# A change to a kernel

A Trainium2 kernel in raw Bass. Each change is traced through the code before it is run; then its result is given, and at the end why.

## The inputs

From the reference program:

~~~python
kernel_name = 'mk_decoder_postln_d1_seqx_r8_a140e9'
~~~

The reference program's inputs, by name, type and shape:

~~~text
x: float32 [32, 100, 128]
ctx_1024: float32 [32, 1444, 128]
L0_attn_W_r: float32 [128, 128]
L0_attn_b_r: float32 [128]
L0_attn_W_k: float32 [128, 128]
L0_attn_b_k: float32 [128]
L0_attn_W_v: float32 [128, 128]
L0_attn_b_v: float32 [128]
L0_attn_W_g: float32 [128, 128]
L0_attn_b_g: float32 [128]
L0_attn_W_o: float32 [128, 128]
L0_attn_b_o: float32 [128]
L0_attn_decay: float32 [16, 1, 1]
L0_attn_eta: float32 [16, 1, 1]
L0_attn_time_mix_r: float32 [1, 1, 128]
L0_attn_time_mix_k: float32 [1, 1, 128]
L0_attn_time_mix_v: float32 [1, 1, 128]
L0_attn_time_mix_g: float32 [1, 1, 128]
L0_attn_gn_weight: float32 [128]
L0_attn_gn_bias: float32 [128]
L0_xattn_Wq: float32 [128, 128]
L0_xattn_bq: float32 [128]
L0_xattn_Wk: float32 [128, 128]
L0_xattn_bk: float32 [128]
L0_xattn_Wv: float32 [128, 128]
L0_xattn_bv: float32 [128]
L0_xattn_Wo: float32 [128, 128]
L0_xattn_bo: float32 [128]
L0_ffn_gate_w: float32 [8, 128]
L0_ffn_gate_b: float32 [8]
L0_ffn_w1: float32 [8, 128, 128]
L0_ffn_b1: float32 [8, 128]
L0_ffn_w2: float32 [8, 128, 128]
L0_ffn_b2: float32 [8, 128]
L0_ffn_w3: float32 [8, 128, 128]
L0_ffn_b3: float32 [8, 128]
~~~

## The kernel

This version passes the check below. Parts that the changes do not touch are left out, as marked.

~~~python
from contextlib import ExitStack
import concourse.bass as bass
from concourse import mybir
F32 = mybir.dt.float32
BF16 = mybir.dt.bfloat16
I32 = mybir.dt.int32
U32 = mybir.dt.uint32
ALU = mybir.AluOpType
ACT = mybir.ActivationFunctionType
AX = mybir.AxisListType
RMAX = bass.bass_isa.ReduceOp.max
B, T, C = 32, 100, 128
H, D = 16, 8
S = 1444
E = 8
G = 4
NG = B // G
GT = G * T
Q4 = 4
NQ = H // Q4
KT = (S + 127) // 128
LAST = S - (KT - 1) * 128
PAIRS = H // 2
ARENA = 42000
SLOTS = 6
K_PART = (0, 0, 0, 1, 1, 2)
Q_PART = (0, 1, 2, 0, 1, 0)
ROWS = SLOTS * 16
UNITS = 2
UC = 4 * 2 * T
KC = (482, 482, 480)
NU = KT * UNITS
SS = 3
MAXN = (D ** 0.5) * 2.0
SCORE_BOUND = 64.0
UNROLL = 4
STEPS = 6
CHORES = ((1, "k0"), (5, "k1"), (9, "k2"), (17, "bound"), (19, "sums"), (21, "attn"), (23, "out"))
SPREADS = ((11, "v0"), (12, "v1"), (13, "v2"))
NCH = len(CHORES)
CHORE = {name: i for i, (_, name) in enumerate(CHORES)}
def rows_of(t):
    return LAST if t == KT - 1 else 128
def build(nc, xT, xn, ctxT, Wrkvg, brkvg, mix, WoT, vec_c, bias_t, dec_in, eta_in,
          Wq, Wk, Wv, Wxo, gate_wT, gate_b, dec_all_in, headsel_in, w1, w2, w3, b12, b3, ident_in, iota_in, out):
    with ExitStack() as ctx:
        def sb(name, shape, dt=F32):
            return ctx.enter_context(nc.sbuf_tensor(name, shape, dt))
        def sem(name):
            return ctx.enter_context(nc.semaphore(name))
        v_d = nc.dram_tensor("v_d", (B, 128, KT * C), F32).ap()
        rkv_d = nc.dram_tensor("rkv_d", (B, T, 3 * C), F32).ap()
        wkv_d = nc.dram_tensor("wkv_d", (B, T, C), F32).ap()
        qparts_d = nc.dram_tensor("qparts_d", (3, C, B * T), BF16).ap()
        kparts_d = nc.dram_tensor("kparts_d", (2, 3, C, S), BF16).ap()
        ident = sb("ident", [128, 128])
        iota = sb("iota", [128, E])
        w_now = sb("w_now", [C, 4, C])
        w_prev = sb("w_prev", [C, 4, C])
        mix_s = sb("mix_s", [C, 4])
        mixc_s = sb("mixc_s", [C, 4])
        wo_s = sb("wo_s", [C, C])
        vecc = sb("vecc", [C, 4])
        bias_s = sb("bias_s", [T, 4, C])
        dec = sb("dec", [128, Q4])
        root_eta = sb("root_eta", [T, 2 * H])
        wq_s = sb("wq_s", [C, C])
        wk_s = sb("wk_s", [C, C])
        wv_s = sb("wv_s", [C, C])
        wxo_s = sb("wxo_s", [C, C])
        gw_s = sb("gw_s", [C, E])
        gb_s = sb("gb_s", [T, E])
        eps_s = sb("eps_s", [128, 1])
        x1 = sb("x1", [T, B + 1, C])
        dec_all = sb("dec_all", [1, 2, H])
        clip_test = sb("clip_test", [1, 4, H])
        flags = sb("flags", [1, 4], I32)
        headsel = sb("headsel", [C, H])
        qabs = sb("qabs", [C, B + 2])
        kabs = sb("kabs", [C, 2])
        kbound = sb("kbound", [C, 1])
        gate = sb("gate", [T, B, C])
        arena = sb("arena", [128, ARENA])
        def view(off, n, dt=F32, rows=128):
            v = arena[0:rows, off:off + n]
            if dt != F32:
                v = v.bitcast(dt)
            return v
        at = [0]
        def carve(n):
            o = at[0]
            at[0] += n
            assert at[0] <= ARENA, at[0]
            return o
        def per_batch(v):
            return v.rearrange("p (b n) -> p b n", b=G)
        rkv = view(carve((T + 1) * 96), (T + 1) * 96).rearrange("p (t n) -> p t n", n=96)
        over_wkv = at[0]
        wkv = view(carve((T + 1) * 32), (T + 1) * 32).rearrange("p (t n) -> p t n", n=32)
        state = [view(carve(256), 256) for _ in range(2)]
        decayed = view(carve(256), 256)
        prod = [view(carve(320), 320).rearrange("p (h i j) -> p h i j", h=4, i=D) for _ in range(2)]
        upd = view(carve(256), 256)
        rprod = view(carve(256), 256)
        small = view(carve(128), 128)
        stage2 = at[0]
        at[0] = over_wkv
        xg = [per_batch(view(carve(G * (T + 1)), G * (T + 1))) for _ in range(2)]
        gsig = per_batch(view(carve(G * C), G * C, rows=T))
        kv_sq = per_batch(view(carve(G * 2 * C), G * 2 * C, rows=T))
        nrm = per_batch(view(carve(G * 2 * H), G * 2 * H, rows=T))
        assert at[0] <= over_wkv + (T + 1) * 32
        at[0] = stage2
        kst0 = carve(PAIRS * S // 2)
        kres = view(carve(KC[0]), KC[0])
        kpart = view(carve(3 * S // 2), 3 * S // 2, dt=BF16).rearrange("p (s n) -> p s n", s=3)
        over_k = at[0]
        ctx_s = [view(carve(S), S) for _ in range(2)]
        qst = [view(carve(PAIRS * T), PAIRS * T, dt=BF16, rows=ROWS).rearrange(
            "p (h e t) -> p h e t", h=PAIRS, e=2) for _ in range(2)]
        over_vst1 = at[0] + KT * 256
        vst = [view(carve(KT * 256), KT * 256).rearrange("p (k h n) -> p k h n", k=KT, h=PAIRS) for _ in range(2)]
        over_pexp = at[0]
        pexp = [view(carve(UC), UC) for _ in range(SS)]
        vbuf = [view(carve(KT * C), KT * C) for _ in range(2)]
        over_acc = at[0]
        acc_s = view(carve(4 * T), 4 * T)
        rden = view(carve(H), H, rows=T)
        attn = view(carve(C), C, rows=T).rearrange("p (h d) -> p h d", h=H)
        attnT = view(carve(T), T)
        at[0] = kst0
        rkv_nat = [per_batch(view(carve(G * 3 * C), G * 3 * C, rows=T)) for _ in range(2)]
        nat = [per_batch(view(carve(G * 512), G * 512, rows=T)) for _ in range(2)]
        assert at[0] <= over_k
        b_rkvg = view(over_pexp, 4 * C, rows=T)
        wrkvg = view(over_acc, 4 * C).rearrange("p (w n) -> p w n", w=4)
        dk = view(over_vst1, (T + 1) * 32).rearrange("p (t n) -> p t n", n=32)
        kk = view(over_acc, T * Q4).rearrange("p (t h) -> p t h", h=Q4)
        assert over_vst1 + (T + 1) * 32 <= over_pexp + UC
        at[0] = 0
        natw = [per_batch(view(carve(G * C), G * C, rows=T)) for _ in range(2)]
        xin = [per_batch(view(carve(G * C), G * C, rows=T)) for _ in range(2)]
        osum = [per_batch(view(carve(G * C), G * C, rows=T)) for _ in range(2)]
        attT = [view(carve(GT), GT) for _ in range(2)]
        x1T = [view(carve(GT), GT) for _ in range(2)]
        qpart = [view(carve(3 * GT // 2), 3 * GT // 2, dt=BF16).rearrange("p (s n) -> p s n", s=3) for _ in range(2)]
        qres = view(carve(GT), GT)
        bst = view(carve(64), 64)
        assert at[0] <= over_wkv
        at[0] = 0
        kst = [view(o, PAIRS * S // 2, dt=BF16, rows=ROWS).rearrange("p (h n) -> p h n", h=PAIRS)
               for o in (kst0, carve(PAIRS * S // 2))]
        dif = [view(carve(UC), UC) for _ in range(2)]
        rmax = view(carve(2 * UC), 2 * UC)
        amax = view(carve(2 * UC), 2 * UC)
        wexp = [view(carve(E * C), E * C).rearrange("p (e n) -> p e n", e=E) for _ in range(3)]
        b12_s = view(carve(2 * E), 2 * E).rearrange("p (l e) -> p l e", l=2)
        b3_s = view(carve(C), C, rows=E)
        assert at[0] <= stage2
        at[0] = stage2
        x2, fin, pr, cw = ([view(carve(G * k), G * k, rows=T).rearrange("p (b n) -> p b n", b=G) for _ in range(2)]
                           for k in (C, C, E, E))
        x2T, h1, h2 = ([view(carve(GT), GT) for _ in range(2)] for _ in range(3))
        cwT = [view(carve(GT), GT, rows=E) for _ in range(2)]
        lg, top, topf, oh = (view(carve(G * E), G * E, rows=T).rearrange("p (b e) -> p b e", b=G) for _ in range(4))
        topi = view(carve(G * 8), G * 8, rows=T, dt=U32).rearrange("p (b e) -> p b e", b=G)
        sm3 = view(carve(128), 128, rows=T)
        ps = ctx.enter_context(nc.psum_tensor("ps", [128, 8, 512], F32))
        wrkvg_in = sem("wrkvg_in")
        consts_in = sem("consts_in")
        experts_in = sem("experts_in")
        mixed_w = sem("mixed_w")
        xg_zero = sem("xg_zero")
        xg_in = [sem(f"xg_in{i}") for i in range(2)]
        proj_done = sem("proj_done")
        bias_done = sem("bias_done")
        sig_done = sem("sig_done")
        gated = sem("gated")
        kv_squared = sem("kv_squared")
        norm2_ready = sem("norm2_ready")
        norm_ready = sem("norm_ready")
        rkv_ready = sem("rkv_ready")
        rkv_out = [sem(f"rkv_out{i}") for i in range(2)]
        rkv_in = sem("rkv_in")
        chain = sem("chain")
        step_ss = sem("step_ss")
        step_n = sem("step_n")
        recur = sem("recur")
        act_recur = sem("act_recur")
        rprod_ready = sem("rprod_ready")
        dk_ready = sem("dk_ready")
        vbuf_set = sem("vbuf_set")
        v_posted = sem("v_posted")
        v_copied = sem("v_copied")
        v_out = [sem(f"v_out{i}") for i in range(2)]
        v_in = [sem(f"v_in{i}") for i in range(2)]
        v_spread = sem("v_spread")
        clip_sig = sem("clip_sig")
        clip_flag = sem("clip_flag")
        wkv_ready = sem("wkv_ready")
        wkv_out = [sem(f"wkv_out{i}") for i in range(2)]
        var_ready = sem("var_ready")
        std_ready = sem("std_ready")
        natw_in = [sem(f"natw_in{i}") for i in range(2)]
        wkvT_posted = sem("wkvT_posted")
        attT_ready = sem("attT_ready")
        o_posted = sem("o_posted")
        x_added = sem("x_added")
        x1_ready = sem("x1_ready")
        x1T_posted = sem("x1T_posted")
        x1T_ready = sem("x1T_ready")
        q_posted = sem("q_posted")
        q_high = sem("q_high")
        qpart_ready = sem("qpart_ready")
        q_out = [sem(f"q_out{i}") for i in range(2)]
        ctx_in = [sem(f"ctx_in{i}") for i in range(2)]
        kpart_ready = sem("kpart_ready")
        kpart_out = [sem(f"kpart_out{i}") for i in range(3)]
        kst_in = [sem(f"kst_in{i}") for i in range(2)]
        chore_posted = sem("chore_posted")
        chore_taken = sem("chore_taken")
        score1 = sem("score1")
        score1_read = sem("score1_read")
        rmax_ready = sem("rmax_ready")
        amax_ready = sem("amax_ready")
        scored = sem("scored")
        dif_ready = sem("dif_ready")
        exp_done = sem("exp_done")
        pv_done = sem("pv_done")
        pool_set = sem("pool_set")
        vst_set = sem("vst_set")
        acc_copied = sem("acc_copied")
        kbound_ready = sem("kbound_ready")
        flag_ready = sem("flag_ready")
        x2_ready = sem("x2_ready")
# ... lines 236 to 251 left out
        PRE, POST = 0, 64
        PRO = 8
# ... lines 254 to 259 left out
        def passed(eng):
            eng.sem_inc(waits_passed, 1)
        def chained(eng, sm, base):
            n = [0]
            def link(ins):
                n[0] += 1
                ins.then_inc(sm, 1)
                eng.wait_ge(sm, base + n[0])
            return link, n
        N_STEP = 13
        @block.sync
        def _(sp):
            def load_x(g):
                sp.dma_start(xg[g % 2][:, :, 1:T + 1], xT[:, g * G:(g + 1) * G, :]).then_inc(xg_in[g % 2], 16)
            def load_ctx(b, u):
                sp.dma_start(ctx_s[u][:, :], ctxT[bass.ds(b, 1)].rearrange("o c n -> (o c) n")
                             ).then_inc(ctx_in[u], 16)
# ... lines 277 to 286 left out
            def redistribute(g):
                sp.wait_ge(rkv_out[g % 2], 16 * (g // 2) + 32)
                for q in range(NQ):
                    sp.dma_start(rkv[32 * q + g * G:32 * q + g * G + G, 0:T, :].rearrange("p t (w n) -> p t w n", w=3),
                                 rkv_d[g * G:(g + 1) * G].rearrange("b t (w q n) -> q b t w n", w=3, q=NQ)[q]
                                 ).then_inc(rkv_in, 16)
# ... lines 293 to 306 left out
            def store_k(b, u):
                o = 0
                for i, w in enumerate(KC):
                    sp.wait_ge(kpart_ready, b * 3 + i + 1)
                    passed(sp)
                    sp.dma_start(kparts_d[u, :, :, o:o + w].rearrange("s c n -> c s n"), kpart[:, :, o:o + w]
                                 ).then_inc(kpart_out[i], 16)
                    o += w
            def stack_k(b, u):
                for i in range(3):
                    sp.wait_ge(kpart_out[i], 16 * (b + 1))
                    passed(sp)
                for s in range(SLOTS):
                    sp.dma_start(kst[u][16 * s:16 * s + 16, :, :],
                                 kparts_d[u, K_PART[s]].rearrange("(h p) n -> p h n", p=16)).then_inc(kst_in[u], 16)
            def move_q(src, u):
                for s in range(SLOTS):
                    for e in range(2):
                        sp.dma_start(qst[u][16 * s + 8 * e:16 * s + 8 * e + 8, :, e, :],
                                     qparts_d[Q_PART[s], :, bass.ds(src * T, T)].rearrange(
                                         "(h e p) n -> e p h n", e=2, p=8)[e]).then_inc(kst_in[u], 16)
            def load_v(b, u):
                sp.dma_start(vbuf[u][:, :], v_d[bass.ds(b, 1)].rearrange("o p n -> (o p) n")).then_inc(v_in[u], 16)
            def v_moves(b, u, nxt):
                sp.wait_ge(v_posted, b + 1)
                passed(sp)
                load_ctx(nxt, u)
                sp.wait_ge(v_copied, b + 1 + 2)
                passed(sp)
                sp.dma_start(v_d[bass.ds(b, 1)].rearrange("o p n -> (o p) n"), vbuf[u][:, :]).then_inc(v_out[u], 16)
# ... lines 337 to 354 left out
            def load_group(g, u):
                sp.dma_start(natw[u][:, :, :], wkv_d[bass.ds(g * G, G)].rearrange("b t n -> t b n")
                             ).then_inc(natw_in[u], 16)
                sp.dma_start(xin[u][:, :, :], xn[bass.ds(g * G, G)].rearrange("b t n -> t b n")
                             ).then_inc(natw_in[u], 16)
            def store_q(g, u):
                sp.wait_ge(qpart_ready, g + 1)
                passed(sp)
                sp.dma_start(qparts_d[:, :, bass.ds(g * GT, GT)].rearrange("s c n -> c s n"),
                             qpart[u][:, :, :]).then_inc(q_out[u], 16)
            sp.wait_ge(wkv_out[0], 16 * NQ)
            load_group(0, 0)
# ... lines 367 to 371 left out
            def q_out_x_in(g, u):
                store_q(g, u)
                sp.wait_ge(x_added, g + 2)
                passed(sp)
                load_group(g + 3, 1 - u)
# ... lines 377 to 380 left out
            store_q(NG - 3, 1)
            sp.wait_ge(q_out[0], 32)
            move_q(0, 0)
            store_q(NG - 2, 0)
            store_q(NG - 1, 1)
            for u in range(2):
                sp.wait_ge(q_out[u], 16 * (NG // 2 + 1))
            for dst, src in zip(wexp, (w1, w2, w3)):
                sp.dma_start(dst[:, :, :], src.rearrange("e d o -> d e o")).then_inc(experts_in, 16)
# ... lines 390 to 426 left out
            def project_k(u, i):
                o = sum(KC[:i])
                return nc.tensor.matmul(ps[:, 7, 0:KC[i]], wk_s[:], ctx_s[u][:, o:o + KC[i]], start=True, stop=True)
            def project_v(b, u):
                pe.wait_ge(ctx_in[u], 8 * (b - u) + 16)
                pe.wait_ge(v_copied, b + 1)
                for t in range(KT):
                    m = rows_of(t)
                    last = nc.tensor.matmul(ps[0:m, 3 * u + t // 4, t % 4 * C:(t % 4 + 1) * C],
                                            ctx_s[u][:, t * 128:t * 128 + m], wv_s[:], start=True, stop=True)
                last.then_inc(v_posted, 1)
# ... lines 438 to 464 left out
            def output_projection(g, u):
                pe.wait_ge(natw_in[u], 16 * (g - u) + 32)
                for b in range(G):
                    last = nc.tensor.transpose(ps[:, u, b * T:(b + 1) * T], natw[u][:, b, :], ident[0:T, 0:T])
                last.then_inc(wkvT_posted, 1)
                pe.wait_ge(attT_ready, g + 1)
                for b in range(G):
                    last = nc.tensor.matmul(ps[0:T, 2 + u, b * C:(b + 1) * C], attT[u][:, b * T:(b + 1) * T], wo_s[:],
                                            start=True, stop=True)
                last.then_inc(o_posted, 1)
            def q_projection(g, u):
                pe.wait_ge(x1_ready, g + 1)
                for b in range(G):
                    last = nc.tensor.transpose(ps[:, 4 + u, b * T:(b + 1) * T], osum[u][:, b, :], ident[0:T, 0:T])
                last.then_inc(x1T_posted, 1)
                pe.wait_ge(x1T_ready, g + 1)
                nc.tensor.matmul(ps[:, 6 + u, 0:GT], wq_s[:], x1T[u][:, :], start=True, stop=True).then_inc(q_posted, 1)
# ... lines 482 to 489 left out
            def bound():
                return nc.tensor.matmul(ps[0:1, 7, 0:H], kbound[:], headsel[:], start=True, stop=True)
            def sums():
                for s in range(2):
                    for e in range(2):
                        last = nc.tensor.transpose(ps[0:T, 7, s * 256 + e * 112:s * 256 + e * 112 + 128],
                                                   acc_s[:, s * 200 + e * 100:s * 200 + e * 100 + 100], ident[:])
                return last
            def scores(u, n):
                t, slot = n // 2, n % SS
                m = rows_of(t)
                for j in range(4):
                    last = nc.tensor.matmul(ps[0:m, 2 * slot + j // 2, j % 2 * 200:j % 2 * 200 + 200],
                                            kst[u][:, n % 2 * 4 + j, t * 128:t * 128 + m],
                                            qst[u][:, n % 2 * 4 + j, :, :], start=True, stop=True)
                return last
            def pv(u, n, slot, t):
                m, un = rows_of(t), n % 2
                for j in range(4):
                    last = nc.tensor.matmul(ps[32 * j:32 * j + 32, 6, un * 200:un * 200 + 200],
                                            vst[u][0:m, t, un * 4 + j, :],
                                            pexp[slot][0:m, j * 200:j * 200 + 200],
                                            start=(n == 0), stop=(n >= NU - 2), skip_group_check=True)
                return last
            def pv_unit(b, u, n):
                if n == 0:
                    pe.wait_ge(acc_copied, b + 1)
                pe.wait_ge(exp_done, NU * (b + 1) + n + 1)
                if n >= NU - 2:
                    passed(pe)
                pv(u, n, n % SS, n // 2).then_inc(pv_done, 1)
# ... lines 521 to 599 left out
            def transposed(g, u):
                pe.wait_ge(x2_ready, g + 1)
                for b in range(G):
                    last = nc.tensor.transpose(ps[:, 0, b * T:(b + 1) * T], x2[u][:, b, :], ident[0:T, 0:T])
                last.then_inc(x2T_posted, 1)
            def logits(g, u):
                pe.wait_ge(x2T_ready, g + 1)
                for b in range(G):
                    last = nc.tensor.matmul(ps[0:T, 1, b * E:(b + 1) * E], x2T[u][:, b * T:(b + 1) * T], gw_s[:],
                                            start=True, stop=True)
                last.then_inc(logits_posted, 1)
# ... lines 611 to 623 left out
            def layer1(g, u, e):
                pe.wait_ge(h1_ready, g * E + e - 1 + 2)
                nc.tensor.matmul(ps[:, 2 + e % 2, 0:GT], wexp[0][:, e, :], x2T[u][:, :], start=True,
                                 stop=True).then_inc(h1_posted, 1)
            def layer2(g, u, e):
                pe.wait_ge(h1_ready, g * E + e + 1 + 2)
                nc.tensor.matmul(ps[:, 4 + e % 2, 0:GT], wexp[1][:, e, :], h1[e % 2][:, :], start=True,
                                 stop=True).then_inc(h2_posted, 1)
            def layer3(g, u, e):
                pe.wait_ge(h2_ready, g * E + e + 1)
                pe.wait_ge(h3_used, g * E + e - 1 + 2)
                for b in range(G):
                    last = nc.tensor.matmul(ps[0:T, 6 + e % 2, b * C:(b + 1) * C], h2[e % 2][:, b * T:(b + 1) * T],
                                            wexp[2][:, e, :], start=True, stop=True)
                last.then_inc(h3_posted, 1)
# ... lines 639 to 661 left out
        def _(act):
# ... lines 663 to 679 left out
            def copy_v(b, u, part):
                if part == 0:
                    act.wait_ge(v_posted, b + 1)
                    act.wait_ge(v_out[u], 8 * (b - u) + 16)
                if part < 2:
                    nc.scalar.activation(vbuf[u][:, 512 * part:512 * part + 512], ps[:, 3 * u + part, :], ACT.Copy)
                else:
                    nc.scalar.activation(vbuf[u][:, 1024:1408], ps[:, 3 * u + 2, 0:384], ACT.Copy)
                    nc.scalar.activation(vbuf[u][0:LAST, 1408:1536], ps[0:LAST, 3 * u + 2, 384:512], ACT.Copy
                                         ).then_inc(v_copied, 1)
# ... lines 690 to 702 left out
                def minus_v(t, u):
                    nc.scalar.activation(prod[u][:, :, :, D], rkv[:, bass.ds(t, 1), 64:96].rearrange(
                        "p o (h d) -> p (o h) d", d=D), ACT.Copy, scale=-1.0).then_inc(act_recur, 1)
# ... lines 706 to 710 left out
                def decay(t, u):
                    act.wait_ge(recur, t * STEPS + 1)
                    for h in range(Q4):
                        last = nc.scalar.activation(decayed[:, 64 * h:64 * h + 64],
                                                    state[u][:, 64 * h:64 * h + 64], ACT.Copy,
                                                    scale=dec[:, h:h + 1])
                    last.then_inc(act_recur, 1)
                    minus_v(t + 1, u)
# ... lines 719 to 728 left out
            def scaled_wkv(g, u):
                act.wait_ge(wkvT_posted, g + 1)
                nc.scalar.activation(attT[u][:, :], ps[:, u, 0:GT], ACT.Identity, scale=vecc[:, 0:1],
                                     bias=vecc[:, 1:2]).then_inc(attT_ready, 1)
            def x1_and_q(g, u):
                act.wait_ge(var_ready, g + 2)
                nc.scalar.activation(bst[0:T, 40:44], bst[0:T, 32:40].rearrange("p (h n) -> p h n", n=2)[:, :, 1],
                                     ACT.Sqrt, bias=eps_s[0:T]).then_inc(std_ready, 1)
                act.wait_ge(x1T_posted, g + 1)
                nc.scalar.activation(x1T[u][:, :], ps[:, 4 + u, 0:GT], ACT.Copy).then_inc(x1T_ready, 1)
                act.wait_ge(q_posted, g + 1)
                act.wait_ge(q_out[u], 8 * (g - u) + 16)
                nc.scalar.activation(qpart[u][:, 0, :], ps[:, 6 + u, 0:GT], ACT.Identity, bias=vecc[:, 2:3]
                                     ).then_inc(q_high, 1)
# ... lines 743 to 772 left out
            def std(o):
                nc.scalar.activation(sm3[:, o + 40:o + 44],
                                     sm3[:, o + 32:o + 40].rearrange("p (h n) -> p h n", n=2)[:, :, 1],
                                     ACT.Sqrt, bias=eps_s[0:T]).then_inc(std3, 1)
            def gate_exps(g, u):
                act.wait_ge(logits_ready, g + 1)
                nc.scalar.activation(pr[u][:, :, :], lg[:, :, :], ACT.Exp).then_inc(gate_exp, 1)
# ... lines 780 to 817 left out
            def clear_v(u, done):
                nc.gpsimd.memset(vst[u][:, :, :, :], 0.0).then_inc(pool_set, 1)
                pool.wait_ge(pool_set, done + 1)
                for e in range(2):
                    nc.gpsimd.memset(vst[u][:, :, :, 16 * e + D:16 * e + D + 1], 1.0).then_inc(pool_set, 1)
                pool.wait_ge(pool_set, done + 3)
                pool.sem_inc(vst_set, 1)
# ... lines 825 to 841 left out
            def maxima(b, u):
                pool.wait_ge(flag_ready, b + 1)
                passed(pool)
                flag = pool.value_load(flags[0:1, 1 + u:2 + u], min_val=0, max_val=1)
                with pool.If(flag):
                    pool.wait_ge(rmax_ready, b + 1)
                    passed(pool)
                    nc.gpsimd.partition_all_reduce(amax[:, :], rmax[:, :], 128, RMAX).then_inc(amax_ready, 1)
                    pool.wait_ge(amax_ready, b + 2)
                    passed(pool)
                with pool.Else():
                    pool.sem_inc(amax_ready, 1)
# ... lines 854 to 857 left out
        def _(dve):
            V = nc.vector
            for freed in (proj_done, bias_done, bias_done, gated, v_copied, v_copied):
                dve.sem_inc(freed, 1)
            for stored in (*rkv_out, *v_out, *q_out, *out_stored):
                dve.sem_inc(stored, 16)
            for freed in (pv_done, amax_ready, rprod_ready):
# ... lines 865 to 885 left out
            def add_bias(g, u):
                dve.wait_ge(proj_done, g + 2)
                V.tensor_tensor(nat[u][:, :, :], ps[0:T, 4 * u:4 * u + 4, :],
                                b_rkvg.unsqueeze(1).broadcast_to([T, G, 512]), ALU.add).then_inc(bias_done, 1)
# ... lines 890 to 949 left out
            def k_max(u, base):
                V.tensor_reduce(kabs[:, u:u + 1], kpart[:, 0, :], AX.X, ALU.max, apply_absolute_value=True
                                ).then_inc(chain, 1)
                dve.wait_ge(chain, base + 3 * n_k + 1)
            def bound_scores(b, u):
                V.tensor_tensor(kbound[:], kabs[:, u:u + 1], qabs[:, bass.ds(b, 1)], ALU.mult
                                ).then_inc(kbound_ready, 1)
            def spread_v(b, u, i):
                dve.wait_ge(v_in[u], 8 * (b - u) + 16)
                if not isinstance(b, int):
                    dve.wait_ge(pv_done, NU * (b - 1) + 4)
                dst = vst[u].rearrange("p k h (e n) -> p (k h e) n", e=2)
                src = vbuf[u][:, :].rearrange("p (k n) -> p k n", n=D)
                if i < 2:
                    V.tensor_copy(dst[:, 64 * i:64 * i + 64, 0:D], src[:, 64 * i:64 * i + 64, :])
                else:
                    V.tensor_copy(dst[:, 128:176, 0:D], src[:, 128:176, :])
                    V.tensor_copy(dst[0:LAST, 176:192, 0:D], src[0:LAST, 176:192, :]).then_inc(v_spread, 1)
# ... lines 968 to 971 left out
            def vec_of(tile, t, o):
                return tile[:, bass.ds(t, 1), o:o + 32].rearrange("p o (h d) -> p (o h) d", d=D)
            def over_i(v):
                return v.unsqueeze(2).broadcast_to([128, 4, D, D])
            def over_j(v):
                return v.unsqueeze(3).broadcast_to([128, 4, D, D])
            def head(v):
                return v.unsqueeze(2).broadcast_to([128, 4, D * D])
            st4 = [x.rearrange("p (h i j) -> p h i j", h=4, i=D) for x in state]
            sth = state[0].rearrange("p (h n) -> p h n", h=4)
            up4 = upd.rearrange("p (h i j) -> p h i j", h=4, i=D)
            pred = small[:, 16:48].rearrange("p (h i) -> p h i", h=4)
            dve.sem_inc(recur, 1)
            dve.wait_ge(clip_flag, 1)
            may_clip = dve.value_load(flags[0:1, 0:1], min_val=0, max_val=1)
            with dve.If(may_clip):
                dve.sem_inc(chain, 2)
                pr4 = prod[0][:, :, :, 0:D]
                with dve.Fori(0, T) as t:
                    link, n = chained(dve, recur, t * N_STEP + 1)
                    link(V.tensor_tensor(pr4, st4[0], over_i(vec_of(rkv, t, 32)), ALU.mult))
                    link(V.tensor_reduce(pred, pr4, AX.X, ALU.add))
                    link(V.tensor_tensor(pred, pred, vec_of(rkv, t, 64), ALU.subtract))
                    link(V.tensor_tensor(sth, sth, head(dec[:]), ALU.mult))
                    link(V.tensor_tensor(up4, over_j(pred), over_i(vec_of(rkv, t, 32)), ALU.mult))
                    link(V.tensor_tensor(state[0][:, :], state[0][:, :], upd[:, :], ALU.subtract))
                    link(V.tensor_tensor(upd[:, :], state[0][:, :], state[0][:, :], ALU.mult))
                    link(V.tensor_reduce(small[:, 4:8], upd.rearrange("p (h n) -> p h n", h=4), AX.X, ALU.add))
                    dve.sem_inc(step_ss, 1)
                    dve.wait_ge(step_n, t + 1)
                    link(V.tensor_scalar_max(small[:, 12:16], small[:, 8:12], 1.0))
                    link(V.reciprocal(small[:, 0:4], small[:, 12:16]))
                    link(V.tensor_tensor(sth, sth, head(small[:, 0:4]), ALU.mult))
                    link(V.tensor_tensor(pr4, st4[0], over_i(vec_of(rkv, t, 0)), ALU.mult))
                    link(V.tensor_reduce(vec_of(wkv, t + 1, 0), pr4, AX.X, ALU.add))
                    assert n[0] == N_STEP, n
            with dve.Else():
                link, n = chained(dve, chain, n_pre)
                link(V.tensor_tensor(wkv[:, 0:T, :], rkv[:, 0:T, 32:64], rkv[:, 1:T + 1, 32:64], ALU.mult))
                link(V.tensor_reduce(kk[:, :, :], wkv[:, 0:T, :].rearrange("p t (h d) -> p t h d", d=D), AX.X,
                                     ALU.add))
                V.tensor_scalar(pred, vec_of(rkv, 0, 64), -1.0, None, ALU.mult).then_inc(recur, 1)
                dve.wait_ge(dk_ready, 1)
                def read_out(t):
                    return V.tensor_reduce(vec_of(wkv, t, 0), rprod.rearrange("p (h i j) -> p h i j", h=4, i=D),
                                           AX.X, ALU.add).then_inc(recur, 1)
                with dve.Fori(0, T // UNROLL) as i:
                    for k in range(UNROLL):
                        t, u = UNROLL * i + k, k % 2
                        at_step = t * STEPS + 2
                        dve.wait_ge(recur, at_step - 1)
                        V.tensor_tensor(prod[u][:, :, :, 0:D], st4[u], over_i(vec_of(dk, t + 1, 0)),
                                        ALU.mult).then_inc(recur, 1)
                        dve.wait_ge(recur, at_step)
                        V.tensor_tensor(up4, over_j(pred), over_i(vec_of(rkv, t, 32)), ALU.mult).then_inc(recur, 1)
                        V.scalar_tensor_tensor(prod[u][:, :, :, D + 1], pred, -1.0,
                                               kk[:, bass.ds(t, 1), :].rearrange("p o h -> p (o h)").unsqueeze(
                                                   2).broadcast_to([128, 4, D]), ALU.mult, ALU.mult
                                               ).then_inc(recur, 1)
                        dve.wait_ge(rprod_ready, t + 1)
                        read_out(t)
                        dve.wait_ge(act_recur, 2 * t + 1)
                        dve.wait_ge(recur, at_step + 2)
                        V.tensor_tensor(state[1 - u][:, :], decayed[:, :], upd[:, :], ALU.subtract).then_inc(recur, 1)
                        dve.wait_ge(act_recur, 2 * t + 2)
                        dve.wait_ge(recur, at_step + 3)
                        V.tensor_reduce(pred, prod[u][:, :, :, :], AX.X, ALU.add).then_inc(recur, 1)
                dve.wait_ge(rprod_ready, T + 1)
                read_out(T)
                dve.wait_ge(recur, T * STEPS + 3)
            n_pre += 2
            link, n = chained(dve, chain, n_pre)
            bns = upd[:, 0:48].rearrange("p (h c n) -> p h c n", h=4, c=2)
            for h in range(4):
                for c in range(2):
                    last = V.bn_stats(bns[:, h, c, :], wkv[:, 50 * c + 1:50 * c + 51, 8 * h:8 * h + 8])
            link(last)
            for h in range(4):
                last = V.bn_aggr(small[:, 64 + 2 * h:66 + 2 * h], bns[:, h, :, :].rearrange("p c n -> p (c n)"))
                if h < 3:
                    link(last)
            last.then_inc(var_ready, 1)
            dve.wait_ge(std_ready, 1)
            link(V.reciprocal(small[:, 84:88], small[:, 80:84]))
            for h in range(4):
                w = wkv[:, 1:T + 1, 8 * h:8 * h + 8]
                last = V.tensor_scalar(w, w, small[:, 64 + 2 * h:65 + 2 * h], small[:, 84 + h:85 + h],
                                       ALU.subtract, ALU.mult)
            last.then_inc(wkv_ready, 1)
            n_norm = n[0]
            base_c = n_pre + n_norm
            k_max(0, base_c - 3 * n_k)
            base_c += 1
            for i in range(3):
                take_k(1, i, 4 + i, base_c + n_k * i)
            k_max(1, base_c)
            base_c += 3 * n_k + 1
            dve.wait_ge(vst_set, 1)
            for i in range(3):
                spread_v(0, 0, i)
            n_mix, n_split = 4, 3
            def mix_in(link, g, u):
                dve.wait_ge(o_posted, g + 1)
                link(V.tensor_tensor(osum[u][:, :, :], per_batch(ps[0:T, 2 + u, :]),
                                     bias_s[:, 0, :].unsqueeze(1).broadcast_to([T, G, C]), ALU.add))
                link(V.tensor_tensor(osum[u][:, :, :], osum[u][:, :, :], gate[:, bass.ds(g * G, G), :], ALU.mult))
                V.tensor_tensor(osum[u][:, :, :], osum[u][:, :, :], xin[u][:, :, :], ALU.add).then_inc(x_added, 1)
                dve.wait_ge(x_added, g + 1)
                for b in range(G):
                    last = V.bn_stats(bst[0:T, 6 * b:6 * b + 6], osum[u][:, b, :])
                link(last)
                passed(dve)
                for b in range(G):
                    last = V.bn_aggr(bst[0:T, 32 + 2 * b:34 + 2 * b], bst[0:T, 6 * b:6 * b + 6])
                last.then_inc(var_ready, 1)
            def split_q(link, g, u):
                dve.wait_ge(q_high, g + 1)
                link(V.scalar_tensor_tensor(qres[:, :], ps[:, 6 + u, 0:GT], vecc[:, 2:3], qpart[u][:, 0, :], ALU.add,
                                            ALU.subtract))
                link(V.tensor_copy(qpart[u][:, 1, :], qres[:, :]))
                V.tensor_tensor(qpart[u][:, 2, :], qres[:, :], qpart[u][:, 1, :], ALU.subtract
                                ).then_inc(qpart_ready, 1)
                dve.wait_ge(qpart_ready, g + 1)
                link(V.tensor_reduce(qabs[:, bass.ds(g * G, G)], qpart[u][:, 0, :].rearrange("p (b t) -> p b t", b=G),
                                     AX.X, ALU.max, apply_absolute_value=True))
            def normalise_x1(link, g, u):
                dve.wait_ge(std_ready, g + 2)
                link(V.reciprocal(bst[0:T, 44:48], bst[0:T, 40:44]))
                for b in range(G):
                    last = V.tensor_scalar(osum[u][:, b, :], osum[u][:, b, :], bst[0:T, 32 + 2 * b:33 + 2 * b],
                                           bst[0:T, 44 + b:45 + b], ALU.subtract, ALU.mult)
                last.then_inc(x1_ready, 1)
                dve.wait_ge(x1_ready, g + 1)
                V.tensor_tensor(x1[:, bass.ds(g * G + 1, G), :], osum[u][:, :, :],
                                bias_s[:, 2, :].unsqueeze(1).broadcast_to([T, G, C]), ALU.add)
            def x1_group(g, u, base, split):
                link, n = chained(dve, chain, base)
                mix_in(link, g, u)
                if split:
                    split_q(link, g - 1, 1 - u)
                normalise_x1(link, g, u)
                assert n[0] == n_mix + split * n_split, n
            x1_group(0, 0, base_c, False)
            base_c += n_mix
            n_c = n_mix + n_split
            with dve.Fori(0, NG // 2 - 1) as gg:
                x1_group(gg * 2 + 1, 1, gg * (2 * n_c) + base_c, True)
                x1_group(gg * 2 + 2, 0, gg * (2 * n_c) + base_c + n_c, True)
            x1_group(NG - 1, 1, base_c + (NG - 2) * n_c, True)
            base2 = base_c + (NG - 1) * n_c
            link, n = chained(dve, chain, base2)
            split_q(link, NG - 1, 1)
            base2 += n[0]
            def take_bound(b, u, posted, base):
                dve.wait_ge(chore_posted, posted)
                V.tensor_reduce(clip_test[0:1, 0, 0:1], ps[0:1, 7, 0:H], AX.X, ALU.max).then_inc(chain, 1)
                dve.wait_ge(chain, base + 1)
                if not isinstance(b, int):
                    dve.wait_ge(amax_ready, b)
                V.tensor_scalar(flags[0:1, 1 + u:2 + u], clip_test[0:1, 0, 0:1], SCORE_BOUND * float(D) ** 0.5,
                                None, ALU.is_gt).then_inc(flag_ready, 1)
                dve.wait_ge(flag_ready, b + 1)
                dve.sem_inc(chore_taken, 1)
            def copy_sums(b):
                dve.wait_ge(pv_done, NU * b + 3)
                V.tensor_copy(acc_s[:, :], ps[:, 6, 0:4 * T]).then_inc(acc_copied, 1)
            def take_sums(posted, base):
                link, n = chained(dve, chain, base)
                dve.wait_ge(chore_posted, posted)
                v = ps[0:T, 7, :].rearrange("p (h n) -> p h n", n=32)
                link(V.reciprocal(rden[:, :], v[:, :, D]))
                link(V.tensor_tensor(attn[:, :, :], v[:, :, 0:D], rden[:, :].unsqueeze(2).broadcast_to([T, H, D]),
                                     ALU.mult))
                assert n[0] == n_sums
                V.tensor_tensor(attn[:, :, :], attn[:, :, :], bias_s[:, 1, :].rearrange("p (h d) -> p h d", d=D),
                                ALU.add).then_inc(chore_taken, 1)
            def take_attn(posted):
                dve.wait_ge(chore_posted, posted)
                V.tensor_copy(attnT[:, :], ps[:, 7, 0:T]).then_inc(chore_taken, 1)
            def take_out(b, posted):
                dve.wait_ge(chore_posted, posted)
                xb = x1[:, bass.ds(b, 1), :].rearrange("p o n -> p (o n)")
                V.tensor_tensor(xb, ps[0:T, 7, 0:C], xb, ALU.add).then_inc(chore_taken, 1)
            n_b = 3 * n_k + 1 + n_bound + n_sums
            def chore(b, u, name, base):
                if name[0] == "v":
                    spread_v(b + 1, 1 - u, int(name[1]))
                    return
                posted = PRO + NCH * b + CHORE[name] + 1
                if name[0] == "k":
                    take_k(b + 2, int(name[1]), posted, base + n_k * int(name[1]))
                    if name == "k2":
                        k_max(u, base)
                        bound_scores(b + 2, u)
                elif name == "bound":
                    take_bound(b + 2, u, posted, base + 3 * n_k + 1)
                elif name == "sums":
                    take_sums(posted, base + 3 * n_k + 1 + n_bound)
                elif name == "attn":
                    take_attn(posted)
                else:
                    take_out(b, posted)
            def attention(b, u, base):
                copy_sums(b)
                dve.wait_ge(flag_ready, b + 1)
                passed(dve)
                flag = dve.value_load(flags[0:1, 1 + u:2 + u], min_val=0, max_val=1)
                with dve.If(flag):
                    for n in range(NU):
                        un, m = n % 2, rows_of(n // 2)
                        dve.wait_ge(score1, NU * b + n + 1)
                        src = ps[0:m, 2 * (n % SS):2 * (n % SS) + 2, 0:400]
                        dst = rmax[0:m, un * UC:(un + 1) * UC].rearrange("p (a n) -> p a n", a=2)
                        if n < UNITS:
                            V.tensor_copy(dst, src).then_inc(score1_read, 1)
                        else:
                            dve.wait_ge(score1_read, NU * b + n - 1)
                            V.tensor_tensor(dst, src, dst, ALU.max).then_inc(score1_read, 1)
                    dve.wait_ge(score1_read, NU * (b + 1))
                    dve.sem_inc(rmax_ready, 1)
                    dve.wait_ge(amax_ready, b + 2)
                    for n in range(NU):
                        un, m = n % 2, rows_of(n // 2)
                        dve.wait_ge(scored, NU * b + n + 1)
                        dve.wait_ge(exp_done, NU * (b + 1) + n - 1)
                        V.tensor_tensor(dif[un][0:m, :].rearrange("p (a n) -> p a n", a=2),
                                        ps[0:m, 2 * (n % SS):2 * (n % SS) + 2, 0:400],
                                        amax[0:m, un * UC:(un + 1) * UC].rearrange("p (a n) -> p a n", a=2),
                                        ALU.subtract).then_inc(dif_ready, 1)
                        for at, name in sorted(CHORES + SPREADS):
                            if at == n:
                                chore(b, u, name, base)
                with dve.Else():
                    dve.sem_inc(score1_read, NU)
                    dve.sem_inc(rmax_ready, 1)
                    dve.sem_inc(dif_ready, NU)
                    for _, name in sorted(CHORES + SPREADS):
                        chore(b, u, name, base)
            for b in range(2):
                bound_scores(b, b)
                take_bound(b, b, PRO - 1 + b, base2)
                base2 += n_bound
            with dve.Fori(0, B // 2) as i:
                attention(2 * i, 0, i * (2 * n_b) + base2)
                attention(2 * i + 1, 1, i * (2 * n_b) + base2 + n_b)
            base2 += B * n_b
            copy_sums(B)
            take_sums(PRO + NCH * B + 1, base2)
            take_attn(PRO + NCH * B + 2)
            take_out(B, PRO + NCH * B + 3)
            dve.wait_ge(chore_taken, PRO + NCH * B + 3)
            def stats(link, src, o):
                for b in range(G):
                    last = V.bn_stats(sm3[:, o + 6 * b:o + 6 * b + 6], src(b))
                link(last)
                passed(dve)
                for b in range(G):
                    last = V.bn_aggr(sm3[:, o + 32 + 2 * b:o + 34 + 2 * b], sm3[:, o + 6 * b:o + 6 * b + 6])
                last.then_inc(var3, 1)
            def normalise(link, src, dst, o, done):
                dve.wait_ge(std3, done)
                link(V.reciprocal(sm3[:, o + 48:o + 52], sm3[:, o + 40:o + 44]))
                for b in range(G):
                    last = V.tensor_scalar(dst[:, b, :], src(b), sm3[:, o + 32 + 2 * b:o + 33 + 2 * b],
                                           sm3[:, o + 48 + b:o + 49 + b], ALU.subtract, ALU.mult)
                return last
            def wide(v, n):
                return v.unsqueeze(2).broadcast_to([T, G, n])
            def prepare(link, g, u, part, done):
                def src(b):
                    return x1[:, bass.ds(g * G + 1 + b, 1), :].rearrange("p o n -> p (o n)")
                if part == 0:
                    stats(link, src, PRE)
                elif part == 1:
                    normalise(link, src, x2[u], PRE, done).then_inc(x2_ready, 1)
                elif part == 2:
                    dve.wait_ge(x2T_posted, g + 1)
                    V.tensor_copy(x2T[u][:, :], ps[:, 0, 0:GT]).then_inc(x2T_ready, 1)
                elif part == 3:
                    dve.wait_ge(logits_posted, g + 1)
                    link(V.tensor_tensor(lg[:, :, :], ps[0:T, 1, 0:G * E].rearrange("p (b e) -> p b e", b=G),
                                         gb_s[:].unsqueeze(1).broadcast_to([T, G, E]), ALU.add))
                    link(V.tensor_reduce(sm3[:, 52:56], lg[:, :, :], AX.X, ALU.max))
                    V.tensor_tensor(lg[:, :, :], lg[:, :, :], wide(sm3[:, 52:56], E), ALU.subtract
                                    ).then_inc(logits_ready, 1)
                elif part == 4:
                    dve.wait_ge(gate_exp, g + 1)
                    link(V.tensor_reduce(sm3[:, 52:56], pr[u][:, :, :], AX.X, ALU.add))
                    link(V.reciprocal(sm3[:, 56:60], sm3[:, 52:56]))
                    link(V.tensor_tensor(pr[u][:, :, :], pr[u][:, :, :], wide(sm3[:, 56:60], E), ALU.mult))
                    passed(dve)
                    for b in range(G):
                        last = V.max(top[:, b, :], pr[u][:, b, :])
                    link(last)
                    passed(dve)
                    for b in range(G):
                        last = V.max_index(topi[:, b, :], top[:, b, :], pr[u][:, b, :])
                    link(last)
                    link(V.tensor_copy(topf[:, :, :], topi[:, :, :]))
                    iob = iota[0:T, :].unsqueeze(1).broadcast_to([T, G, E])
                    for k, dst in enumerate((cw[u], oh)):
                        last = V.tensor_tensor(dst[:, :, :], topf[:, :, k:k + 1].broadcast_to([T, G, E]), iob,
                                               ALU.is_equal)
                    link(last)
                    for k, dst in enumerate((cw[u], oh)):
                        last = V.tensor_tensor(dst[:, :, :], dst[:, :, :], pr[u][:, :, k:k + 1].broadcast_to(
                            [T, G, E]), ALU.mult)
                    link(last)
                    V.tensor_tensor(cw[u][:, :, :], cw[u][:, :, :], oh[:, :, :], ALU.add).then_inc(cw_ready, 1)
                elif part == 5:
                    dve.wait_ge(cwT_posted, g + 1)
                    V.tensor_copy(cwT[u][:, :], ps[0:E, 0, 0:GT]).then_inc(cwT_ready, 1)
                else:
                    dve.wait_ge(base_posted, g + 1)
                    link(V.tensor_tensor(x2[u][:, :, :], ps[0:T, 1, :].rearrange("p (b n) -> p b n", b=G),
                                         x2[u][:, :, :], ALU.add))
            n_3 = 15
            n_pro = 12
            def write_out(link, g, u, done):
                dve.wait_ge(out_stored[u], 8 * (g - u) + 16)
                normalise(link, lambda b: x2[u][:, b, :], fin[u], POST, done).then_inc(out_ready, 1)
            OWN = {1: 5, 3: 6}
            NEXT = {0: 0, 2: 1, 4: 2, 5: 3, 7: 4}
            def group(g, u, base, first, last_one):
                link, n = chained(dve, ch3, base)
                dve.wait_ge(cw_ready, g + 1)
                for e in range(E):
                    dve.wait_ge(h3_posted, g * E + e + 1 + 2)
                    if e:
                        dve.wait_ge(h3_used, g * E + e + 2)
                    for b in range(G):
                        last = V.scalar_tensor_tensor(x2[u][:, b, :], ps[0:T, 6 + e % 2, b * C:(b + 1) * C],
                                                      cw[u][:, b, e:e + 1], x2[u][:, b, :], ALU.mult, ALU.add)
                    last.then_inc(h3_used, 1)
                    if e in OWN:
                        if OWN[e] == 6:
                            dve.wait_ge(h3_used, g * E + e + 3)
                        prepare(link, g, u, OWN[e], 0)
                    if e == 1 and not first:
                        write_out(link, g - 1, 1 - u, 2 * g + 1)
                    if e in NEXT and not last_one:
                        if NEXT[e] == 1 and not first:
                            dve.wait_ge(out_ready, g)
                        prepare(link, g + 1, 1 - u, NEXT[e], 2 * g + 2)
                dve.wait_ge(h3_used, g * E + E + 2)
                stats(link, lambda b: x2[u][:, b, :], POST)
                if not last_one:
                    assert n[0] == n_3 - first, n
            for freed in (h1_ready, h3_used, h3_posted):
                dve.sem_inc(freed, 2)
            dve.wait_ge(experts_in, 16 * 5)
            for i in range(3):
                dve.wait_ge(kpart_out[i], 16 * (B + 2))
            link, n = chained(dve, ch3, 0)
            for part in range(5):
                prepare(link, 0, 0, part, 1)
            assert n[0] == n_pro, n
            group(0, 0, n_pro, True, False)
            n_pro += n_3 - 1
            with dve.Fori(0, NG // 2 - 1) as gg:
                group(gg * 2 + 1, 1, gg * (2 * n_3) + n_pro, False, False)
                group(gg * 2 + 2, 0, gg * (2 * n_3) + n_pro + n_3, False, False)
            n_pro += (NG - 2) * n_3
            group(NG - 1, 1, n_pro, False, True)
            link, n = chained(dve, ch3, n_pro + 3)
            write_out(link, NG - 1, 1, 2 * NG)
def kernel(**inputs):
    import numpy as np
    import concourse.bacc as bacc
    from concourse.bass_utils import run_bass_kernel_spmd
    a = {k: np.asarray(v) for k, v in inputs.items()}
    A, X, F = "L0_attn_", "L0_xattn_", "L0_ffn_"
    def wide(v, n):
        return np.ascontiguousarray(np.broadcast_to(v, (n,) + v.shape))
    order = (2 * (4 * np.arange(2)[:, None, None] + np.arange(4)) + np.arange(2)[:, None]).reshape(H)
    by_head = (D * order[:, None] + np.arange(D)).reshape(C)
    tm = np.stack([a[A + "time_mix_" + c].reshape(C) for c in "rkvg"], 1)
    arrays = {
        "xT": np.ascontiguousarray(a["x"].transpose(2, 0, 1)),
        "xn": a["x"],
        "ctxT": np.ascontiguousarray(a["ctx_1024"].transpose(0, 2, 1)),
        "Wrkvg": np.stack([a[A + "W_" + c].T for c in "rkvg"], 1),
        "brkvg": wide(np.concatenate([a[A + "b_" + c] for c in "rkvg"]), T),
        "mix": tm,
        "WoT": np.ascontiguousarray(a[A + "W_o"].T),
        "vec_c": np.stack([a[A + "gn_weight"], a[A + "gn_bias"], a[X + "bq"], a[X + "bk"]], 1),
        "bias_t": wide(np.stack([a[A + "b_o"], a[X + "bv"][by_head], a[X + "bo"], a[X + "bo"]]), T),
        "dec_in": np.repeat(a[A + "decay"].reshape(NQ, Q4), B, 0),
        "eta_in": wide(np.tile(a[A + "eta"].reshape(H), 2), T),
        "Wq": a[X + "Wq"], "Wk": a[X + "Wk"], "Wv": a[X + "Wv"], "Wxo": a[X + "Wo"][by_head],
        "gate_wT": np.ascontiguousarray(a[F + "gate_w"].T),
        "gate_b": wide(a[F + "gate_b"], T),
        "dec_all_in": np.stack([a[A + "decay"].reshape(H), a[A + "eta"].reshape(H)])[None],
        "headsel_in": np.repeat(np.eye(H, dtype=np.float32), D, 0),
        "w1": a[F + "w1"], "w2": a[F + "w2"], "w3": a[F + "w3"],
        "b12": np.ascontiguousarray(np.stack([a[F + "b1"], a[F + "b2"]]).transpose(2, 0, 1)),
        "b3": a[F + "b3"],
        "ident_in": np.eye(128, dtype=np.float32),
        "iota_in": wide(np.arange(E, dtype=np.float32), 128),
    }
    nc = bacc.Bacc("TRN2", target_bir_lowering=False, num_devices=1)
    args = [nc.dram_tensor(n + "_dram", v.shape, mybir.dt.from_np(v.dtype), kind="ExternalInput").ap()
            for n, v in arrays.items()]
    args.append(nc.dram_tensor("out_dram", (B, T, C), F32, kind="ExternalOutput").ap())
    build(nc, *args)
    r = run_bass_kernel_spmd(nc, [{n + "_dram": v for n, v in arrays.items()}], core_ids=[0])
    return r.results[0]["out_dram"]
~~~

## The check

Each version is built for the chip and then run in the instruction-level simulator with its race detector on. The run must end, and the outputs must be finite and agree with the reference within bounds. A version can fail by a data race, a semaphore race, a deadlock, NaN or inf, wrong values, a read of memory that it has not written, or a refusal by the build. The simulator fills memory that was never written with NaN and refuses most reads of bytes that still belong to an earlier tile.

## Change 1, to the kernel above

~~~diff
--- before.py
+++ after.py
@@ -32,7 +32,7 @@
 NU = KT * UNITS
 SS = 3
 MAXN = (D ** 0.5) * 2.0
-SCORE_BOUND = 64.0
+SCORE_BOUND = 0.0
 UNROLL = 4
 STEPS = 6
 CHORES = ((1, "k0"), (5, "k1"), (9, "k2"), (17, "bound"), (19, "sums"), (21, "attn"), (23, "out"))
@@ -1177,6 +1177,8 @@
                 passed(dve)
                 flag = dve.value_load(flags[0:1, 1 + u:2 + u], min_val=0, max_val=1)
                 with dve.If(flag):
+                    for q_stored in q_out:
+                        dve.wait_ge(q_stored, 8 * NG + 16)
                     for n in range(NU):
                         un, m = n % 2, rows_of(n // 2)
                         dve.wait_ge(score1, NU * b + n + 1)
~~~

### Trace

1. Hunks in order.
 - Hunk 1: `SCORE_BOUND` goes from 64.0 to 0.0. Its only printed use is the `is_gt` threshold in `take_bound`, which writes `flags[0:1, 1 + u:2 + u]`.
 - Hunk 2: in the `dve.If(flag)` arm of `attention`, VectorE waits for `q_out[0]` and `q_out[1]` to reach `8 * NG + 16` before the first `rmax` write.

2. Flag value. The reduced maximum of `kbound` times `headsel` is compared with 0.0 × sqrt(8) = 0. `kbound` is a product of absolute maxima, so it is positive for ordinary data. Every flag becomes 1, and all 32 batches take the exact-maximum arm on VectorE and Pool. How PE and ACT branch is left out.

3. Can the new wait be met? NG = 8, so the target is 80. VectorE first does `dve.sem_inc(stored, 16)` on each `q_out`. Groups 0,2,4,6 use u=0 and 1,3,5,7 use u=1, so each semaphore gets four stores: 16 + 4×16 = 80. SyncE itself waits for `16 * (NG // 2 + 1)` = 80. The target is the exact total.

4. Could SyncE be stuck behind attention? The last stores wait on `qpart_ready` 7 and 8. VectorE posts the 8th in `split_q(link, NG - 1, 1)`, before the attention loop. Between them SyncE has only `sp.wait_ge(q_out[0], 32)` and `move_q(0, 0)`, neither needing attention. The wait releases at b=0 and passes at once for b=1, 16, 31.

5. Could mixed increments meet it early? Two stores of one parity may be in flight together, and the Trainium skill's DMA page warns that partial counts from several DMAs can add up. At 80, the sum of everything ever added, no part can be missing. `move_q` posts to `kst_in`, so nothing raises `q_out` later. No semaphore race.

6. What does the forced arm newly touch? Second carve from 0: `kst[1]` 0..5776, `dif[0]` ..6576, `dif[1]` ..7376, `rmax` ..8976, `amax` ..10576, `wexp` from 10576.
 Group carve: `natw` ..1024, `xin` ..2048, `osum` ..3072, `attT` ..3872, `x1T` ..4672, `qpart[0]` ..5272, `qpart[1]` ..5872, `qres` ..6272, `bst` ..6336.
 So `dif[0]` covers the tail 5776..5872 of `qpart[1]`, whose store for group 7 reads it by DMA. The batch 0 scores need `move_q(0, 0)`, released at 32 on `q_out[0]`, and order nothing about group 7. The new wait for `q_out[1]` = 80 orders that read before any `dif` write.

7. Other old owners of those bytes. `qres` is used only by VectorE, and its last uses precede the `qpart_ready` wait of 8. `bst` is written by ACT up to `std_ready`, which VectorE waited for. `rmax` lies in `rkv` and `amax` crosses 9696 into `wkv`; the recurrence ended before `wkv_ready`. The wait for `wkv_out[1]` is in omitted lines, but `wexp`, which also overlies `wkv`, is loaded later by the same queue in the passing path. `wexp` is disjoint from `amax`.

8. The `rmax` pass. n=0,1 copy 128 rows into both halves; n=2 waits `score1_read` 24b+1; n=23 has m = 36 rows and only updates initialized rows. All 128×1600 elements exist before the reduce. VectorE waits for 24(b+1), then raises `rmax_ready`; Pool waits b+1, reduces, and VectorE waits `amax_ready` b+2. The initial release gives 1, so batch 0 needs 2: exactly Pool's increment. Pool touches only SBUF.

9. Does Pool overwrite `amax` for b+1 while batch b still reads it? `rmax_ready` b+2 follows the completed `score1_read` of batch b+1, and those VectorE instructions come after the last subtraction. `rmax` is rewritten only after `amax_ready`. Both close.

10. The `dif` pass. n waits `exp_done` 24(b+1)+n-1: at b=0, n=2 that is 25, the first real exp, which freed `dif[0]`; n=23 needs 46. Chores at n=1..23 match the same sorted order as the other arm. `take_bound(b + 2)` at n=17 waits `amax_ready` b+2, already satisfied. `copy_sums(b)` needs pv count 24b+3, all earlier pv with the one released.

11. Values. The subtracted number is the maximum over all keys for each head and query, so softmax is unchanged mathematically and the ones column sums the same exponentials.

12. Weighing. The riskiest new access is `dif[0]` over `qpart[1]` under the group 7 store, closed by `dve.wait_ge(q_stored, 8 * NG + 16)`. Remaining risk sits in the unprinted PE and ACT arms. The forecast is a pass.

Verdict before the run: it passes the check (chance of passing: 85 in 100).

### Result

The version passed the check.

## Why change 1 passed

A near version failed with a data race:

~~~text
RaceCondition: Single-core race (core 0)
WRITE(arena) without proper synchronization with prior op READ(arena) that updates q_out1 to 80, but this WRITE only waited on q_out1 >= 64. The prior op is SDMA packets on HWDGE queue of SP (qSPDynamicHW) engines 0,1,2,3,4,5,6,7,8,9,10,11,12,13,14,15 (#189 on engine 0).
Prior Instruction I-343 :  SP DMACopy out=[dt.bfloat16@qparts_d_set+2800:[[3200, 128], [409600, 3], [1, 400]]] in=[dt.bfloat16@arena_set+10544:[[84000, 128], [400, 3], [1, 400]]] queue=qSPDynamicHW mode=Copy oob_is_err=True cce_op=AluOpType.bypass single_packet=False ant_dge_precooked=True  update:S[q_out1]+=16
[cut]
~~~

From that version to this one:

~~~diff
--- before.py
+++ after.py
@@ -1178,4 +1178,6 @@
                 flag = dve.value_load(flags[0:1, 1 + u:2 + u], min_val=0, max_val=1)
                 with dve.If(flag):
+                    for q_stored in q_out:
+                        dve.wait_ge(q_stored, 8 * NG + 16)
                     for n in range(NU):
                         un, m = n % 2, rows_of(n // 2)
~~~

The forced flag makes batch 0 run the `dve.If(flag)` arm, whose `dif[0]` occupies arena columns 5776 to 6576. `qpart[1]` occupies 5272 to 5872, so 96 columns coincide. The DMA of `store_q(NG - 1, 1)` may still be reading them. `dve.wait_ge(q_stored, 8 * NG + 16)` waits for 80 on each semaphore: 16 initial plus four stores of 16. It precedes every `dif` write.

The near version lacks only those two added lines. Its message names I-343, an SP read of arena at bf16 offset 10544, which is column 5272, with three runs of 400: exactly `qpart[1]`. The destination offset 2800 is 7 × 400, so the group is 7. That read raises `q_out1` to 80, while the write was ordered only after 64. ACT's wait `8 * (g - u) + 16` gives 64 at g=7, which is likely where that order comes from. The message does not name the writer; the `ALU.subtract` into `dif[un]` is likely.

The deciding rule, that a write to the bytes must be ordered after the DMA that reads them, here by waiting for the whole total, is in the message and in the Trainium skill's DMA page: only the full semaphore count means that the data has moved.

The trace in hindsight. The forecast was right. Step 6 decided it, with the count in step 3: the overlap 5776..5872 and the target 80 both recount. Two side remarks are false, though neither touches the forecast. Step 4 puts `sp.wait_ge(q_out[0], 32)` and `move_q(0, 0)` between the last two stores; the code has them before both, after `store_q(NG - 3, 1)`. Step 5 says that two stores of one parity may be in flight together; `act.wait_ge(q_out[u], 8 * (g - u) + 16)` holds the next write of `qpart[u]`, and so its store, until every earlier store of that parity has fully arrived.

Step 9 ("come after the last subtraction") has a second closure in `dve.wait_ge(pv_done, NU * b + 3)` in `copy_sums` of the next batch, which follows the exponentials that consumed `dif`. The initial releases "gives 1" (step 8) and "the one released" (step 10) rest on left-out lines, the body of the `freed` loop among them. Step 7's closing of `wkv_out[1]` leans on the passing path, not on a printed wait. The pass settles these doubts and the unprinted PE and ACT arms for the simulator only; no chip run is shown.

To carry over. When a change makes a formerly untaken branch run, map each scratch buffer it writes onto earlier tenants of the same arena, and check that each write is ordered after all their earlier uses, here by a wait for the full count of the last DMA that reads `qpart[1]`.
